# Second-layer attention: what the GpSimd causal-mask step issues between its semaphore wait and its two selects

A Trainium2 kernel in raw Bass, reviewed for correctness before it was run.

## The reference

~~~python
import numpy as np
import jax
import jax.numpy as jnp
def _softmax(x, axis=-1):
    return jax.nn.softmax(x, axis=axis)
def _gelu(x):
    return jax.nn.gelu(x, approximate=True)
def _silu(x):
    return jax.nn.silu(x)
def _sigmoid(x):
    return jax.nn.sigmoid(x)
def _layernorm(x, axis=-1, eps=1e-05):
    m = jnp.mean(x, axis=axis, keepdims=True)
    v = jnp.var(x, axis=axis, keepdims=True)
    return (x - m) / jnp.sqrt(v + eps)
def _scatter_add(tgt, idx, src, axis=0):
    return tgt.at[idx].add(src)
def _segment_sum(src, seg, n):
    return jax.ops.segment_sum(src, seg, n)
kernel_name = 'mk_adaln_d2_jaxref_r8_de5126'
def setup_inputs(seed: int=0):
    np.random.seed(seed)
    _w = jnp.asarray
    def _L0_attn_setup():
        import jax, jax.numpy as jnp
        import numpy as np
        D_MODEL = 128
        N_HEADS = 16
        HIDDEN = max(8, D_MODEL // 2)
        EPS = 1e-12
        key = jax.random.key(seed)
        ks = jax.random.split(key, 12)
        s = 0.02
        inp = {'x': jax.random.normal(ks[0], (8, 128, D_MODEL), dtype=jnp.float32), 'Wq': jax.random.normal(ks[1], (D_MODEL, D_MODEL), dtype=jnp.float32) * s, 'bq': jnp.zeros((D_MODEL,), dtype=jnp.float32), 'Wk': jax.random.normal(ks[2], (D_MODEL, D_MODEL), dtype=jnp.float32) * s, 'bk': jnp.zeros((D_MODEL,), dtype=jnp.float32), 'Wv': jax.random.normal(ks[3], (D_MODEL, D_MODEL), dtype=jnp.float32) * s, 'bv': jnp.zeros((D_MODEL,), dtype=jnp.float32), 'Wo': jax.random.normal(ks[4], (D_MODEL, D_MODEL), dtype=jnp.float32) * s, 'bo': jnp.zeros((D_MODEL,), dtype=jnp.float32), 'g': jnp.zeros((N_HEADS,), dtype=jnp.float32), 'Wg1': jax.random.normal(ks[5], (HIDDEN, D_MODEL), dtype=jnp.float32) * s, 'bg1': jnp.zeros((HIDDEN,), dtype=jnp.float32), 'Wg2': jax.random.normal(ks[6], (N_HEADS, HIDDEN), dtype=jnp.float32) * s, 'bg2': jnp.zeros((N_HEADS,), dtype=jnp.float32)}
        return inp
    _L0_attn_in = _L0_attn_setup()
    def _L0_ffn_setup():
        import jax, jax.numpy as jnp
        import numpy as np
        D_MODEL = 128
        E = 4
        MIN_E = 1
        TH_LO = 0.5
        TH_HI = 2.0
        key = jax.random.key(seed)
        ks = jax.random.split(key, 12)
        B, N, D, H = (4, 256, D_MODEL, 2 * D_MODEL)
        s = 0.02
        return {'x': jax.random.normal(ks[0], (B, N, D), dtype=jnp.float32), 'gate_w': jax.random.normal(ks[1], (D, E), dtype=jnp.float32) * s, 'gate_b': jnp.zeros((E,), dtype=jnp.float32), 'dp_w1': jax.random.normal(ks[2], (D, D // 2), dtype=jnp.float32) * s, 'dp_b1': jnp.zeros((D // 2,), dtype=jnp.float32), 'dp_w2': jax.random.normal(ks[3], (D // 2, 1), dtype=jnp.float32) * s, 'dp_b2': jnp.zeros((1,), dtype=jnp.float32), 'ew1': jax.random.normal(ks[4], (E, D, H), dtype=jnp.float32) * s, 'eb1': jnp.zeros((E, H), dtype=jnp.float32), 'ew2': jax.random.normal(ks[5], (E, H, D), dtype=jnp.float32) * s, 'eb2': jnp.zeros((E, D), dtype=jnp.float32)}
    _L0_ffn_in = _L0_ffn_setup()
    _L0_c = _w((lambda *s: np.random.randn(*s).astype(np.float32) * 0.05)(32, 128))
    _L0_wmod = _w((lambda *s: np.random.randn(*s).astype(np.float32) * 0.05)(128, 6 * 128) * 128 ** (-0.5))
    def _L1_attn_setup():
        import jax, jax.numpy as jnp
        import numpy as np
        B, S, D, H = (2, 256, 128, 16)
        MASK_VAL = -50000.0
        key = jax.random.key(seed)
        k1, k2, k3, k4 = jax.random.split(key, 4)
        s = 1.0 / np.sqrt(D)
        return {'x': jax.random.normal(k1, (B, S, D), dtype=jnp.float32), 'Wq': jax.random.normal(k2, (D, D), dtype=jnp.float32) * s, 'Wkv': jax.random.normal(k3, (D, 2 * D), dtype=jnp.float32) * s, 'Wo': jax.random.normal(k4, (D, D), dtype=jnp.float32) * s}
    _L1_attn_in = _L1_attn_setup()
    def _L1_ffn_setup():
        import jax, jax.numpy as jnp
        import numpy as np
        B, T, C, E, K, H = (4, 128, 128, 8, 2, 512)
        key = jax.random.key(seed)
        ks = jax.random.split(key, 7)
        s = 0.02
        return {'x': jax.random.normal(ks[0], (B, T, C), dtype=jnp.float32), 'Wg': jax.random.normal(ks[1], (C, E), dtype=jnp.float32) * s, 'bg': jnp.zeros((E,), dtype=jnp.float32), 'W1': jax.random.normal(ks[2], (E, C, H), dtype=jnp.float32) * s, 'b1': jnp.zeros((E, H), dtype=jnp.float32), 'W2': jax.random.normal(ks[3], (E, H, C), dtype=jnp.float32) * s, 'b2': jnp.zeros((E, C), dtype=jnp.float32)}
    _L1_ffn_in = _L1_ffn_setup()
    _L1_c = _w((lambda *s: np.random.randn(*s).astype(np.float32) * 0.05)(32, 128))
    _L1_wmod = _w((lambda *s: np.random.randn(*s).astype(np.float32) * 0.05)(128, 6 * 128) * 128 ** (-0.5))
    _d = {'L0_attn_x': _L0_attn_in['x'], 'L0_attn_Wq': _L0_attn_in['Wq'], 'L0_attn_bq': _L0_attn_in['bq'], 'L0_attn_Wk': _L0_attn_in['Wk'], 'L0_attn_bk': _L0_attn_in['bk'], 'L0_attn_Wv': _L0_attn_in['Wv'], 'L0_attn_bv': _L0_attn_in['bv'], 'L0_attn_Wo': _L0_attn_in['Wo'], 'L0_attn_bo': _L0_attn_in['bo'], 'L0_attn_g': _L0_attn_in['g'], 'L0_attn_Wg1': _L0_attn_in['Wg1'], 'L0_attn_bg1': _L0_attn_in['bg1'], 'L0_attn_Wg2': _L0_attn_in['Wg2'], 'L0_attn_bg2': _L0_attn_in['bg2'], 'L0_ffn_gate_w': _L0_ffn_in['gate_w'], 'L0_ffn_gate_b': _L0_ffn_in['gate_b'], 'L0_ffn_dp_w1': _L0_ffn_in['dp_w1'], 'L0_ffn_dp_b1': _L0_ffn_in['dp_b1'], 'L0_ffn_dp_w2': _L0_ffn_in['dp_w2'], 'L0_ffn_dp_b2': _L0_ffn_in['dp_b2'], 'L0_ffn_ew1': _L0_ffn_in['ew1'], 'L0_ffn_eb1': _L0_ffn_in['eb1'], 'L0_ffn_ew2': _L0_ffn_in['ew2'], 'L0_ffn_eb2': _L0_ffn_in['eb2'], 'L0_c': _L0_c, 'L0_wmod': _L0_wmod, 'L1_attn_Wq': _L1_attn_in['Wq'], 'L1_attn_Wkv': _L1_attn_in['Wkv'], 'L1_attn_Wo': _L1_attn_in['Wo'], 'L1_ffn_Wg': _L1_ffn_in['Wg'], 'L1_ffn_bg': _L1_ffn_in['bg'], 'L1_ffn_W1': _L1_ffn_in['W1'], 'L1_ffn_b1': _L1_ffn_in['b1'], 'L1_ffn_W2': _L1_ffn_in['W2'], 'L1_ffn_b2': _L1_ffn_in['b2'], 'L1_c': _L1_c, 'L1_wmod': _L1_wmod}
    _x0 = _d['L0_attn_x']
    _d['L0_attn_x'] = jax.random.normal(jax.random.fold_in(jax.random.key(seed), 1), (32, 256, 128), dtype=_x0.dtype)
    del _x0
    return _d
def reference(L0_attn_x, L0_attn_Wq, L0_attn_bq, L0_attn_Wk, L0_attn_bk, L0_attn_Wv, L0_attn_bv, L0_attn_Wo, L0_attn_bo, L0_attn_g, L0_attn_Wg1, L0_attn_bg1, L0_attn_Wg2, L0_attn_bg2, L0_ffn_gate_w, L0_ffn_gate_b, L0_ffn_dp_w1, L0_ffn_dp_b1, L0_ffn_dp_w2, L0_ffn_dp_b2, L0_ffn_ew1, L0_ffn_eb1, L0_ffn_ew2, L0_ffn_eb2, L0_c, L0_wmod, L1_attn_Wq, L1_attn_Wkv, L1_attn_Wo, L1_ffn_Wg, L1_ffn_bg, L1_ffn_W1, L1_ffn_b1, L1_ffn_W2, L1_ffn_b2, L1_c, L1_wmod):
    def _L0_attn_ref(x, Wq, bq, Wk, bk, Wv, bv, Wo, bo, g, Wg1, bg1, Wg2, bg2):
        import jax, jax.numpy as jnp
        import numpy as np
        D_MODEL = 128
        N_HEADS = 16
        HIDDEN = max(8, D_MODEL // 2)
        EPS = 1e-12
        B, T, D = x.shape
        H, dk = (N_HEADS, D // N_HEADS)
        def proj(W, b):
            return (x @ W.T + b).reshape(B, T, H, dk).transpose(0, 2, 1, 3)
        Q = proj(Wq, bq)
        K = proj(Wk, bk)
        V = proj(Wv, bv)
        Qn = Q / jnp.maximum(jnp.linalg.norm(Q, axis=-1, keepdims=True), EPS)
        Kn = K / jnp.maximum(jnp.linalg.norm(K, axis=-1, keepdims=True), EPS)
        scores = jnp.einsum('bhqd,bhkd->bhqk', Qn, Kn) / jnp.sqrt(jnp.float32(dk))
        attn = jax.nn.softmax(scores, axis=-1)
        head_outs = jnp.einsum('bhqk,bhkd->bhqd', attn, V)
        gate_static = jax.nn.sigmoid(g)[None, :, None, None]
        h = jax.nn.gelu(x @ Wg1.T + bg1, approximate=False)
        gate_logits = (h @ Wg2.T + bg2).mean(axis=1)
        gate_dynamic = jax.nn.sigmoid(gate_logits)[:, :, None, None]
        head_outs = head_outs * (gate_static * gate_dynamic)
        out = head_outs.transpose(0, 2, 1, 3).reshape(B, T, D)
        return out @ Wo.T + bo
    def _L0_ffn_ref(x, gate_w, gate_b, dp_w1, dp_b1, dp_w2, dp_b2, ew1, eb1, ew2, eb2):
        import jax, jax.numpy as jnp
        import numpy as np
        D_MODEL = 128
        E = 4
        MIN_E = 1
        TH_LO = 0.5
        TH_HI = 2.0
        B, N, D = x.shape
        xf = x.reshape(B * N, D)
        T = B * N
        h = jax.nn.relu(xf @ dp_w1 + dp_b1)
        entropy = jax.nn.softplus(h @ dp_w2 + dp_b2)[:, 0]
        norm = jnp.clip((entropy - TH_LO) / (TH_HI - TH_LO), 0.0, 1.0)
        k_tok = jnp.clip(jnp.round(MIN_E + norm * (E - MIN_E)).astype(jnp.int32), MIN_E, E)
        logits = xf @ gate_w + gate_b
        top_logits, top_idx = jax.lax.top_k(logits, E)
        pos = jnp.arange(E)
        sel = pos[None, :] < k_tok[:, None]
        masked = jnp.where(sel, top_logits, -jnp.inf)
        w_top = jax.nn.softmax(masked, axis=-1)
        dense_w = jnp.zeros((T, E), dtype=xf.dtype).at[jnp.arange(T)[:, None], top_idx].set(w_top)
        hid = jax.nn.relu(jnp.einsum('td,edh->teh', xf, ew1) + eb1[None, :, :])
        y = jnp.einsum('teh,ehd->ted', hid, ew2) + eb2[None, :, :]
        out = jnp.einsum('te,ted->td', dense_w, y)
        return out.reshape(B, N, D)
    def _L1_attn_ref(x, Wq, Wkv, Wo):
        import jax, jax.numpy as jnp
        import numpy as np
        B, S, D, H = (2, 256, 128, 16)
        MASK_VAL = -50000.0
        b, sl, d = x.shape
        h = H
        hd = d // h
        scale = hd ** (-0.5)
        q = x @ Wq
        kv = x @ Wkv
        k, v = jnp.split(kv, 2, axis=-1)
        q = q.reshape(b, sl, h, hd).transpose(0, 2, 1, 3)
        k = k.reshape(b, sl, h, hd).transpose(0, 2, 1, 3)
        v = v.reshape(b, sl, h, hd).transpose(0, 2, 1, 3)
        dots = jnp.einsum('bhid,bhjd->bhij', q * scale, k)
        causal = jnp.tril(jnp.ones((sl, sl), dtype=bool))
        dots = jnp.where(causal, dots, MASK_VAL)
        attn = jax.nn.softmax(dots, axis=-1)
        out = jnp.einsum('bhij,bhjd->bihd', attn, v).reshape(b, sl, d)
        return out @ Wo
    def _L1_ffn_ref(x, Wg, bg, W1, b1, W2, b2):
        import jax, jax.numpy as jnp
        import numpy as np
        B, T, C, E, K, H = (4, 128, 128, 8, 2, 512)
        Bx, Tx, Cx = x.shape
        xf = x.reshape(Bx * Tx, Cx)
        N = xf.shape[0]
        gate = xf @ Wg + bg
        topv, topi = jax.lax.top_k(gate, K)
        probs = jax.nn.softmax(topv, axis=-1)
        comb = jnp.zeros((N, E), dtype=xf.dtype).at[jnp.arange(N)[:, None], topi].set(probs)
        h = jax.nn.relu(jnp.einsum('nc,ecf->nef', xf, W1) + b1)
        y = jnp.einsum('nef,efc->nec', h, W2) + b2
        out = jnp.einsum('nec,ne->nc', y, comb)
        return out.reshape(Bx, Tx, Cx)
    x = L0_attn_x
    mod = (_silu(L0_c) @ L0_wmod).reshape(L0_c.shape[0], 6, 1, -1)
    sa, ca, ga, sb, cb, gb = (mod[:, 0], mod[:, 1], mod[:, 2], mod[:, 3], mod[:, 4], mod[:, 5])
    ga = (2 * (ga >= 0) - 1) * jnp.maximum(jnp.abs(ga), 0.25)
    gb = (2 * (gb >= 0) - 1) * jnp.maximum(jnp.abs(gb), 0.25)
    h = _layernorm(x, axis=-1) * (1 + ca) + sa
    x = x + ga * _L0_attn_ref(h, L0_attn_Wq, L0_attn_bq, L0_attn_Wk, L0_attn_bk, L0_attn_Wv, L0_attn_bv, L0_attn_Wo, L0_attn_bo, L0_attn_g, L0_attn_Wg1, L0_attn_bg1, L0_attn_Wg2, L0_attn_bg2)
    h = _layernorm(x, axis=-1) * (1 + cb) + sb
    x = x + gb * _L0_ffn_ref(h, L0_ffn_gate_w, L0_ffn_gate_b, L0_ffn_dp_w1, L0_ffn_dp_b1, L0_ffn_dp_w2, L0_ffn_dp_b2, L0_ffn_ew1, L0_ffn_eb1, L0_ffn_ew2, L0_ffn_eb2)
    mod = (_silu(L1_c) @ L1_wmod).reshape(L1_c.shape[0], 6, 1, -1)
    sa, ca, ga, sb, cb, gb = (mod[:, 0], mod[:, 1], mod[:, 2], mod[:, 3], mod[:, 4], mod[:, 5])
    ga = (2 * (ga >= 0) - 1) * jnp.maximum(jnp.abs(ga), 0.25)
    gb = (2 * (gb >= 0) - 1) * jnp.maximum(jnp.abs(gb), 0.25)
    h = _layernorm(x, axis=-1) * (1 + ca) + sa
    x = x + ga * _L1_attn_ref(h, L1_attn_Wq, L1_attn_Wkv, L1_attn_Wo)
    h = _layernorm(x, axis=-1) * (1 + cb) + sb
    x = x + gb * _L1_ffn_ref(h, L1_ffn_Wg, L1_ffn_bg, L1_ffn_W1, L1_ffn_b1, L1_ffn_W2, L1_ffn_b2)
    return x
_drawn_inputs = setup_inputs
def setup_inputs(seed=0):
    import zlib
    import numpy as np
    out = dict(_drawn_inputs(seed))
    spreads = {'L0_attn_bq': (0.0, 0.8),
     'L0_attn_bk': (0.0, 0.8),
     'L0_attn_bv': (0.0, 0.8),
     'L0_attn_bo': (0.0, 0.306),
     'L0_attn_g': (0.0, 0.8),
     'L0_attn_bg1': (0.0, 0.8),
     'L0_attn_bg2': (0.0, 0.8),
     'L0_ffn_gate_b': (0.0, 0.348),
     'L0_ffn_dp_b1': (0.0, 0.1),
     'L0_ffn_eb1': (0.0, 0.8),
     'L0_ffn_eb2': (0.0, 0.319),
     'L1_ffn_bg': (0.0, 0.543),
     'L1_ffn_b1': (0.0, 0.8),
     'L1_ffn_b2': (0.0, 0.441)}
    factors = {'L0_attn_Wq': 8.0,
     'L0_attn_Wk': 8.0,
     'L0_attn_Wv': 8.0,
     'L0_attn_Wo': 8.0,
     'L0_attn_Wg1': 8.0,
     'L0_attn_Wg2': 8.0,
     'L0_ffn_ew1': 5.076,
     'L0_ffn_ew2': 3.889,
     'L1_ffn_Wg': 2.838,
     'L1_ffn_W1': 5.23,
     'L1_ffn_W2': 4.087}
    for name, (base, spread) in spreads.items():
        noise = np.random.default_rng([zlib.crc32(name.encode()), seed]).standard_normal(out[name].shape)
        drawn = base * np.exp(spread * noise) if base else spread * noise
        out[name] = jnp.asarray(drawn.astype(out[name].dtype))
    for name, factor in factors.items():
        out[name] = (out[name] * factor).astype(out[name].dtype)
    return out
~~~

## The kernel before

This version passed the check below.

Parts that the change does not touch are left out, as marked.

~~~python
from contextlib import ExitStack
import concourse.bass as bass
from concourse import mybir
F32 = mybir.dt.float32
F16 = mybir.dt.float16
BF16 = mybir.dt.bfloat16
I32 = mybir.dt.int32
ALU = mybir.AluOpType
ACT = mybir.ActivationFunctionType
AX = mybir.AxisListType
B, T, D = 32, 256, 128
P = 128
TT = T // P
NT = B * TT
H, DH = 16, 8
HG = 4
NJ = H // HG
HID = 64
E0, F0 = 4, 2
E1, F1 = 8, 4
GT = 4
NG = NT // GT
LN_EPS = 1e-5
NORM_EPS = 1e-12
SCALE = DH ** -0.5
NEG = -1e30
MSHIFT = 256.0
CH = 8
import math
K_CUTS = [(math.log(math.exp(0.5 + 1.5 * (c - 1.0) / 3.0) - 1.0), op)
          for c, op in ((1.5, ALU.is_ge), (2.5, ALU.is_gt), (3.5, ALU.is_ge))]
SA, CA, GA, SB, CB, GB = range(6)
NX = [HID, E0 + HID, 0, E1]
NMOD = [(0, SA, CA), (0, SB, CB), (1, SA, CA), (1, SB, CB)]
def program(nc, a, out):
    ctx = ExitStack()
    with ctx:
        def sb(name, shape, dt=F32):
            return ctx.enter_context(nc.sbuf_tensor(name, shape, dt))
        def pb(name, shape, dt=F32):
            return ctx.enter_context(nc.psum_tensor(name, shape, dt))
        def sem(name):
            return ctx.enter_context(nc.semaphore(name))
        x_sb = sb("x_sb", [P, NT, D])
        hT = sb("hT", [P, NT * P])
        rows = sb("rows", [P, B, D])
        modT = [sb(f"modT{l}", [P, 6, B]) for l in range(2)]
        wqkv = [sb(f"wqkv{l}", [P, 3 * D]) for l in range(2)]
        wo = [sb(f"wo{l}", [P, D]) for l in range(2)]
        bqkv = sb("bqkv", [P, 3 * D])
        bo = sb("bo", [P, D])
        wx = [sb("wx0", [P, NX[0]]), sb("wx1", [P, NX[1]]), None, sb("wx3", [P, NX[3]])]
        bx = [sb("bx0", [P, NX[0]]), sb("bx1", [P, NX[1]]), None, sb("bx3", [P, NX[3]])]
        dpw2 = sb("dpw2", [P, HID])
        dpb2 = sb("dpb2", [P, 1])
        wg2 = sb("wg2", [HID, H])
        bg2 = sb("bg2", [B, H])
        gst = sb("gst", [B, H])
        shared = sb("shared", [P, 2 * E1 * F1 * P])
        half = E1 * F1 * P
        w1 = [sb("w1_0", [P, E0, F0 * P]), shared[:, 0:half].rearrange("p (e f) -> p e f", e=E1)]
        w2 = [sb("w2_0", [P, E0 * F0, D]), shared[:, half:2 * half].rearrange("p (e d) -> p e d", d=D)]
        b1 = [sb("b1_0", [P, E0 * F0]), sb("b1_1", [P, E1 * F1])]
        b2 = [sb("b2_0", [E0, D]), sb("b2_1", [E1, D])]
        logit = [sb("logit0", [P, NT, E0]), sb("logit1", [P, NT, E1])]
        comb = [sb("comb0", [P, NT, E0]), sb("comb1", [P, NT, E1])]
        zdp = sb("zdp", [P, NT, 1])
        gsum = sb("gsum", [HID, B])
        gateB = sb("gateB", [P, B, H])
        ident = sb("ident", [P, P])
        ident16 = sb("ident16", [P, P], F16)
        identb = sb("identb", [P, P], BF16)
        ones = sb("ones", [P, 1])
        maskT = sb("maskT", [P, P], BF16)
        maskQ = sb("maskQ", [P, P], BF16)
        cT = [sb(f"cT{l}", [P, B]) for l in range(2)]
        ce = [sb(f"ce{l}", [P, B]) for l in range(2)]
        pt = sb("pt", [P, 4, 2, 512])
        free = pt[:].rearrange("p a b c -> p (a b c)")
        wmod = [free[:, l * 6 * D:(l + 1) * 6 * D] for l in range(2)]
        graw, gsign, gmag = [free[0:B, 12 * D + n * 4 * D:12 * D + (n + 1) * 4 * D].rearrange(
            "p (n d) -> p n d", n=4) for n in range(3)]
        gl = sb("gl", [B, H])
        gs = sb("gs", [B, H])
        stats = sb("stats", [P, NT, 6])
        mean = sb("mean", [P, NT])
        rstd = sb("rstd", [P, NT])
        dev = sb("dev", [P, NT])
        var = sb("var", [P, NT])
        z = sb("z", [P, 2, TT, D])
        hcur = sb("hcur", [P, 2, T])
        xt = sb("xt", [P, 2, TT, HID + E0])
        rt = sb("rt", [P, NT, E1])
        rank = sb("rank", [P, NT, E1])
        rm = sb("rm", [P, NT, 1])
        kt = sb("kt", [P, NT, 1])
        ha = sb("ha", [P, T])
        qkv = sb("qkv", [P, 3, TT, D])
        qk = qkv[:, 0:2]
        sq = sb("sq", [P, 2, TT, D])
        n2 = sb("n2", [P, 2 * TT * H, 1])
        rn = sb("rn", [P, 2 * TT * H, 1])
        nt = sb("nt", [P, 2 * TT * H, 1])
        st = sb("st", [P, 2, TT * H, 4, DH], F16)
        qsT = sb("qsT", [P, NJ, T], F16)
        qz = shared[:, 0:HG * NJ * T].bitcast(F16).rearrange("p (b g j t) -> p b g j t", b=2, g=HG, j=NJ)
        ksT = sb("ksT", [P, 2, NJ, T], F16)
        vs = sb("vs", [P, 2, TT, H, 32])
        oT = sb("oT", [P, NJ, T])
        rs = sb("rs", [P, TT * H, 1])
        an = sb("an", [P, TT * H, DH])
        aT = sb("aT", [P, T])
        ao = sb("ao", [P, TT, D])
        mx = sb("mx", [P, TT, NJ, HG])
        hid = pt[:].rearrange("p (e a) b n -> p e (a b) n", e=2)
        ccur = [sb("ccur0", [P, 2, GT, E0]), sb("ccur1", [P, 2, GT, E1])]
        cTr = [sb("cTr0", [E0, GT * P]), sb("cTr1", [E1, GT * P])]
        acc = sq[:].rearrange("p w t d -> p (w t) d")
        SP = [pb("SP0", [P, 2, 512]), pb("SP1", [P, 2, 512])]
        OP = pb("OP", [P, 2, 512])
        M = pb("M", [P, 2, 512])
        bank = [SP[0][:, 0, :], SP[0][:, 1, :], SP[1][:, 0, :], SP[1][:, 1, :],
                OP[:, 0, :], OP[:, 1, :], M[:, 0, :], M[:, 1, :]]
        g_dram = [nc.dram_tensor(f"g_dram{n}", (B, D), F32, kind="Internal").ap() for n in range(4)]
        gate_dram = nc.dram_tensor("gate_dram", (B, H), F32, kind="Internal").ap()
        phase_end = sem("phase_end")
        w_in, late_in = sem("w_in"), sem("late_in")
        x_in = [sem(f"x_in{i}") for i in range(8)]
        row_out, row_in, gate_out, gate_in = sem("row_out"), sem("row_in"), sem("gate_out"), sem("gate_in")
        y_out = sem("y_out")
        masks = sem("masks")
        idents = sem("idents")
        silu_e, silu_r = sem("silu_e"), sem("silu_r")
        mod_mm, mod_cp, g_mm, g_fin = sem("mod_mm"), sem("mod_cp"), sem("g_mm"), sem("g_fin")
        gl_mm, gl_in, gl_exp, gl_fin = sem("gl_mm"), sem("gl_in"), sem("gl_exp"), sem("gl_fin")
        def sems(kind, n, names):
            return {k: sem(f"{kind}{n}_{k}") for k in names.split()}
        norm_s = [sems("norm", n, "z zT h hT x xin gelu gmm gsum rexp") for n in range(4)]
        att_s = [sems("att", l, "h proj sel qkv stack sT sE mfill mred mrow score exp pv o oT an aT aE wo x qz guess rn vs")
                 for l in range(2)]
        exp_s = [sems("exp", l, "c cT cE hid relu y b2 acc done") for l in range(2)]
        block = ctx.enter_context(nc.Block())
        ENGINES = 5
        def phase(eng, n):
            eng.drain().then_inc(phase_end, 1)
            eng.wait_ge(phase_end, ENGINES * n)
        LOADS = [(wqkv[0], "wqkv0"), (wqkv[1], "wqkv1"), (wo[0], "wo0"), (wo[1], "wo1"),
                 (bqkv, "bqkv0"), (bo, "bo0"), (wx[0], "wx0"), (wx[1], "wx1"), (wx[3], "wx3"),
                 (bx[0], "bx0"), (bx[1], "bx1"), (bx[3], "bx3"), (dpw2, "dpw2"), (dpb2, "dpb2"),
                 (wg2, "wg2"), (bg2, "bg2"), (gst, "g"), (b1[0], "b1_0"), (b1[1], "b1_1"),
                 (b2[0], "b2_0"), (b2[1], "b2_1")]
        FIRST = [(cT[0], "cT0"), (cT[1], "cT1"), (wmod[0], "wmod0"), (wmod[1], "wmod1")]
        LATE = [(w1[0], "w1_0"), (w2[0], "w2_0")]
        LAST = [(w1[1], "w1_1"), (w2[1], "w2_1")]
        @block.sync
        def _(sp):
            for dst, name in FIRST:
                sp.dma_start(dst[:, :], a[name]).then_inc(w_in, 16)
            xd = a["x"].rearrange("b (t p) d -> p (b t) d", p=P)
            for i in range(8):
                sp.dma_start(x_sb[:, i * 8:i * 8 + 8, :], xd[:, i * 8:i * 8 + 8, :]).then_inc(x_in[i], 16)
            for dst, name in LATE:
                sp.dma_start(dst[:], a[name]).then_inc(late_in, 16)
            sp.wait_ge(g_fin, 1)
            for n in range(4):
                sp.dma_start(g_dram[n], graw[:, n, :]).then_inc(row_out, 16)
            def spread(n):
                sp.wait_ge(row_out, 64)
                sp.dma_start(rows[:].rearrange("p b d -> p (b d)"),
                             g_dram[n].rearrange("b d -> (b d)").partition_broadcast(P)).then_inc(row_in, 16)
            spread(0)
            sp.wait_ge(gl_fin, 1)
            sp.dma_start(gate_dram, gs[:]).then_inc(gate_out, 16)
            sp.wait_ge(gate_out, 16)
            sp.dma_start(gateB[:].rearrange("p b h -> p (b h)"),
                         gate_dram.rearrange("b h -> (b h)").partition_broadcast(P)).then_inc(gate_in, 16)
            phase(sp, 1)
            phase(sp, 2)
            for n in range(1, 4):
                if n == 3:
                    for dst, name in LAST:
                        sp.dma_start(dst, a[name]).then_inc(late_in, 16)
                spread(n)
                phase(sp, 2 * n + 1)
                if n < 3:
                    phase(sp, 2 * n + 2)
            od = out.rearrange("b (t p) d -> p (b t) d", p=P)
            with sp.Fori(0, NG) as g:
                sp.wait_ge(exp_s[1]["done"], g + 1)
                sp.dma_start(od[:, bass.ts(g, GT), :], x_sb[:, bass.ts(g, GT), :]).then_inc(y_out, 16)
            sp.wait_ge(y_out, 16 * NG)
            phase(sp, 8)
        @block.gpsimd
        def _(pool):
            one_s = ones[:, 0:1].to_broadcast([P, T])
            pool.memset(ident[:], 0.0)
            pool.memset(maskT[:], 0.0)
            pool.memset(maskQ[:], 0.0)
            pool.memset(ones[:], 1.0)
            pool.drain()
            pool.affine_select(out=ident[:], in_=ident[:], compare_op=ALU.not_equal, fill=1.0,
                               base=0, pattern=[[-1, P]], channel_multiplier=1)
            pool.affine_select(out=maskT[:], in_=maskT[:], compare_op=ALU.is_ge, fill=NEG,
                               base=0, pattern=[[1, P]], channel_multiplier=-1)
            pool.affine_select(out=maskQ[:], in_=maskQ[:], compare_op=ALU.is_ge, fill=NEG,
                               base=0, pattern=[[-1, P]], channel_multiplier=1)
            pool.drain()
            pool.tensor_copy(ident16[:], ident[:])
            pool.tensor_copy(identb[:], ident[:])
            pool.memset(vs[:], 0.0)
            pool.memset(shared[:, 0:HG * NJ * T], 0.0)
            pool.drain()
            pool.memset(vs[:, :, :, :, DH:DH + 1], 1.0)
            pool.drain().then_inc(idents, 1)
            def keep(n):
                s = norm_s[n]
                def one(b, par):
                    pool.wait_ge(s["h"], b + 1)
                    pool.tensor_tensor(hT[:, bass.ts(b, T)], hcur[:, par, :], one_s[:, 0:T],
                                       ALU.mult).then_inc(s["hT"], 1)
                with pool.Fori(0, B // 2) as i:
                    for par in range(2):
                        one(2 * i + par, par)
            def attention(l):
                s = att_s[l]
                def fetch(b, first=False):
                    if not first:
                        pool.wait_ge(s["proj"], 2 * b)
                    pool.tensor_tensor(ha[:], hT[:, bass.ts(b, T)], one_s[:, 0:T], ALU.mult).then_inc(s["h"], 1)
                def newton(b):
                    pool.wait_ge(s["guess"], b + 1)
                    for k in range(3):
                        pool.tensor_tensor(nt[:], rn[:], rn[:], ALU.mult)
                        pool.drain()
                        pool.tensor_tensor(nt[:], nt[:], n2[:], ALU.mult)
                        pool.drain()
                        pool.tensor_scalar(nt[:], nt[:], -0.5, 1.5, ALU.mult, ALU.add)
                        pool.drain()
                        last = pool.tensor_tensor(rn[:], rn[:], nt[:], ALU.mult)
                        if k < 2:
                            pool.drain()
                    last.then_inc(s["rn"], 1)
                def place_v(b, par, first=False):
                    pool.wait_ge(s["qkv"], b + 1)
                    if not first:
                        pool.wait_ge(s["pv"], CH * (b - 1))
                    v = qkv[:, 2].rearrange("p t (h d) -> p (t h) d", d=DH)
                    pool.tensor_tensor(vs[:, par, :, :, 0:DH].rearrange("p t h d -> p (t h) d"), v, one_s[:, 0:T].rearrange("p (n d) -> p n d", d=DH),
                                       ALU.mult).then_inc(s["vs"], 1)
                def select(b, u):
                    pool.wait_ge(s["exp"], CH * b + u + 1)
                    pool.wait_ge(phase_end, ENGINES * 5)
                    for i in range(2):
                        diag = pt[:, u % 4, i, :].rearrange("p (k q) -> p k q", k=2)[:, :, 0:P]
                        last = pool.affine_select(out=diag, in_=diag, compare_op=ALU.is_ge, fill=0.0, base=0,
                                                  pattern=[[0, 2], [1, P]], channel_multiplier=-1)
                    last.then_inc(s["sel"], 1)
                def one(b, par, first=False, ahead=3):
                    if ahead >= 1:
                        if l == 0:
                            newton(b + 1)
                        place_v(b + 1, 1 - par, first)
                    if l:
                        for u in range(CH):
                            select(b, u)
                    if ahead >= 3:
                        fetch(b + 3)
                fetch(0, True)
                fetch(1)
                if l == 0:
                    newton(0)
                place_v(0, 0, True)
                fetch(2)
                one(0, 0, True)
                one(1, 1)
                with pool.Fori(1, B // 2 - 2) as i:
                    for par in range(2):
                        one(2 * i + par, par)
                one(B - 4, 0)
                one(B - 3, 1, ahead=2)
                one(B - 2, 0, ahead=1)
                one(B - 1, 1, ahead=0)
            def experts(l):
                s = exp_s[l]
                def one(g, par, first=False):
                    if not first:
                        pool.wait_ge(s["done"], g - 1)
                        pool.wait_ge(s["cT"], g - 1)
                    pool.tensor_copy(ccur[l][:, par], comb[l][:, bass.ts(g, GT), :]).then_inc(s["c"], 1)
                one(0, 0, True)
                one(1, 1, True)
                with pool.Fori(1, NG // 2) as i:
                    for par in range(2):
                        one(2 * i + par, par)
            keep(0)
            phase(pool, 1)
            attention(0)
            phase(pool, 2)
            keep(1)
            phase(pool, 3)
            experts(0)
            phase(pool, 4)
            keep(2)
            pool.memset(st[:], 0.0)
            pool.drain()
            pool.memset(st[:, 1, :, 3, 0:1], MSHIFT)
            phase(pool, 5)
            attention(1)
            phase(pool, 6)
            keep(3)
            phase(pool, 7)
            experts(1)
            phase(pool, 8)
        @block.scalar
        def _(act):
            for dst, name in LOADS:
                act.dma_start(dst[:], a[name]).then_inc(w_in, 16)
            act.wait_ge(w_in, 16 * (len(FIRST) + len(LOADS)))
            for l in range(2):
                act.activation(ce[l][:], cT[l][:], ACT.Exp, scale=-1.0).then_inc(silu_e, 1)
            def norm(n):
                s, (l, sh, sc) = norm_s[n], NMOD[n]
                def mod(b, par, first=False):
                    act.wait_ge(s["zT"], b + 1)
                    if not first:
                        act.wait_ge(s["hT"], b - 1)
                        if NX[n]:
                            act.wait_ge(s["x"], b - 1)
                    act.activation(hcur[:, par, :], bank[par][:, 0:T], ACT.Identity,
                                   bias=modT[l][:, sh, bass.ds(b, 1)],
                                   scale=modT[l][:, sc, bass.ds(b, 1)]).then_inc(s["h"], 1)
                def gelu(b, par):
                    act.wait_ge(s["xin"], b + 1)
                    act.activation(xt[:, par, :, 0:HID], xt[:, par, :, 0:HID], ACT.Gelu).then_inc(s["gelu"], 1)
                def one(b, par, first=False, lag=True):
                    mod(b, par, first)
                    if n == 0 and lag:
                        gelu(b - 1, 1 - par)
                one(0, 0, True, False)
                one(1, 1, True)
                with act.Fori(1, B // 2) as i:
                    for par in range(2):
                        one(2 * i + par, par)
                if n == 0:
                    gelu(B - 1, 1)
            act.wait_ge(mod_cp, 2)
            norm(0)
            act.wait_ge(gl_in, 1)
            act.activation(gl[:], gl[:], ACT.Exp, scale=-1.0)
            act.activation(gs[:], gst[:], ACT.Exp, scale=-1.0)
            act.drain().then_inc(gl_exp, 1)
            phase(act, 1)
            def attention(l):
                s = att_s[l]
                W = 512 if l == 0 else 384
                def prep(b, par, first=False):
                    n = 3 if l else 2
                    if not first:
                        act.wait_ge(s["qz"], b)
                    for i, dst in enumerate([qsT[:], ksT[:, par]]):
                        act.wait_ge(s["sT"], n * b + i + 1)
                        act.activation(dst.rearrange("p j t -> p (j t)"),
                                       M[:, i, :].bitcast(F16), ACT.Copy).then_inc(s["sE"], 1)
                def prep_again(b, par):
                    if l:
                        act.wait_ge(s["sT"], 3 * b + 3)
                        act.activation(qsT[:].rearrange("p j t -> p (j t)"),
                                       M[:, 0, :].bitcast(F16), ACT.Copy).then_inc(s["sE"], 1)
                def tail_o(b, first=False):
                    for i in range(2):
                        act.wait_ge(s["pv"], CH * b + 4 * i + 4)
                        act.activation(oT[:].rearrange("p j t -> p (j t)")[:, i * 512:i * 512 + 512],
                                       OP[:, i, :], ACT.Copy).then_inc(s["o"], 1)
                def tail_a(b):
                    act.wait_ge(s["aT"], b + 1)
                    act.activation(aT[:], (OP[:, 1] if l else M[:, 0])[:, 0:T], ACT.Copy).then_inc(s["aE"], 1)
                def exp(b, u, first=False):
                    act.wait_ge(s["score"], CH * b + u + 1)
                    if not (first and u < 4):
                        act.wait_ge(s["pv"], CH * b + u - 3)
                    act.activation(pt[:, u % 4, :, 0:W], SP[u % 2][:, :, 0:W], ACT.Exp,
                                   scale=SCALE).then_inc(s["exp"], 1)
                def one(b, par, first=False, tail=True, nxt=True):
                    if tail:
                        tail_o(b - 1)
                    for u in range(CH):
                        exp(b, u, first)
                        if u == (3 if l else 2) and tail:
                            tail_a(b - 1)
                        if u == (1 if l else 6) and nxt:
                            prep(b + 1, 1 - par)
                    if nxt:
                        prep_again(b + 1, 1 - par)
                prep(0, 0, True)
                prep_again(0, 0)
                one(0, 0, True, tail=False)
                one(1, 1)
                with act.Fori(1, B // 2 - 1) as i:
                    for par in range(2):
                        one(2 * i + par, par)
                one(B - 2, 0)
                one(B - 1, 1, nxt=False)
                tail_o(B - 1)
                tail_a(B - 1)
            def router():
                act.wait_ge(norm_s[1]["rexp"], 1)
            def experts(l, E, F):
                s = exp_s[l]
                def one(g, par, first=False):
                    for e in range(E):
                        for f in range(F):
                            k = e * F + f
                            act.wait_ge(s["hid"], E * F * g + k + 1)
                            if f == 0 and not (first and par == 0 and e < 2):
                                act.wait_ge(s["y"], E * g + e - 1)
                            act.activation(hid[:, e % 2, f, :], bank[k % 4], ACT.Relu,
                                           bias=b1[l][:, k:k + 1]).then_inc(s["relu"], 1)
                one(0, 0, True)
                one(1, 1, True)
                with act.Fori(1, NG // 2) as i:
                    for par in range(2):
                        one(2 * i + par, par)
            attention(0)
            phase(act, 2)
            norm(1)
            act.wait_ge(norm_s[1]["rexp"], 1)
            act.activation(rt[:, :, 0:E0], rt[:, :, 0:E0], ACT.Exp).then_inc(norm_s[1]["gelu"], 1)
            phase(act, 3)
            experts(0, E0, F0)
            phase(act, 4)
            norm(2)
            phase(act, 5)
            attention(1)
            phase(act, 6)
            norm(3)
            act.wait_ge(norm_s[3]["rexp"], 1)
            act.activation(rt[:, :, 0:E1], rt[:, :, 0:E1], ACT.Exp).then_inc(norm_s[3]["gelu"], 1)
            phase(act, 7)
            experts(1, E1, F1)
            phase(act, 8)
        @block.vector
        def _(dve):
            dve.wait_ge(silu_e, 2)
            for l in range(2):
                dve.tensor_scalar(ce[l][:], ce[l][:], 1.0, None, ALU.add)
            dve.drain()
            for l in range(2):
                dve.reciprocal(ce[l][:], ce[l][:])
            dve.drain()
            for l in range(2):
                dve.tensor_tensor(ce[l][:], ce[l][:], cT[l][:], ALU.mult).then_inc(silu_r, 1)
            for l in range(2):
# ... lines 453 to 697 left out
            def route(n, l, E):
# ... lines 699 to 709 left out
                L = logit[l]
# ... lines 711 to 784 left out
        def _(pe):
# ... lines 786 to 800 left out
            def norm(n):
# ... lines 802 to 819 left out
                def gate_sum(b, par, first=False):
# ... lines 821 to 825 left out
                    for t in range(TT):
                        last = pe.matmul(bank[4 + par][0:HID, 0:1], xt[:, par, t, 0:HID], ones[:],
                                         start=(t == 0), stop=(t == TT - 1))
                    last.then_inc(s["gmm"], 1)
# ... lines 830 to 1027 left out
            def experts(l, E, F):
                s = exp_s[l]
                N = GT * P
# ... lines 1031 to 1121 left out
def kernel(**inputs):
# ... lines 1123 to 1126 left out
    aps = {n: nc.dram_tensor(f"in_{n}", v.shape, F32, kind="ExternalInput").ap() for n, v in arrays.items()}
    out = nc.dram_tensor("out", (B, T, D), F32, kind="ExternalOutput").ap()
# ... lines 1129 to 1132 left out
~~~

## The change

In the second attention layer, GpSimd zeroes the future positions of each diagonal block of exponentiated scores. It does this after the ScalarE exponential and before the value matmuls. The step used to pass a second wait, on the phase semaphore, before its two `affine_select` calls. The new version issues a one-column GpSimd multiply into a scratch tile, so the `exp` wait is followed by a cheap engine instruction and the masking arithmetic stays the same.

~~~diff
--- before.py
+++ after.py
@@ -70,8 +70,9 @@
         ident = sb("ident", [P, P])
         ident16 = sb("ident16", [P, P], F16)
         identb = sb("identb", [P, P], BF16)
         ones = sb("ones", [P, 1])
+        spare = sb("spare", [P, 1])
         maskT = sb("maskT", [P, P], BF16)
         maskQ = sb("maskQ", [P, P], BF16)
         cT = [sb(f"cT{l}", [P, B]) for l in range(2)]
         ce = [sb(f"ce{l}", [P, B]) for l in range(2)]
@@ -248,9 +249,9 @@
                     pool.tensor_tensor(vs[:, par, :, :, 0:DH].rearrange("p t h d -> p (t h) d"), v, one_s[:, 0:T].rearrange("p (n d) -> p n d", d=DH),
                                        ALU.mult).then_inc(s["vs"], 1)
                 def select(b, u):
                     pool.wait_ge(s["exp"], CH * b + u + 1)
-                    pool.wait_ge(phase_end, ENGINES * 5)
+                    pool.tensor_tensor(spare[:], ones[:], ones[:], ALU.mult)
                     for i in range(2):
                         diag = pt[:, u % 4, i, :].rearrange("p (k q) -> p k q", k=2)[:, :, 0:P]
                         last = pool.affine_select(out=diag, in_=diag, compare_op=ALU.is_ge, fill=0.0, base=0,
                                                   pattern=[[0, 2], [1, P]], channel_multiplier=-1)
~~~

## The check

The check is the build for the chip, then a run in the instruction-level simulator with its race detector on. The run must end, and the outputs must be finite and agree with the reference within bounds. The ways it can end:

A. it passes
B. a data race: two accesses to the same memory (SBUF, PSUM or DRAM) that nothing orders, a PSUM bank conflict among them
C. a semaphore race: a wait that different increments can meet, or an increment or clear that is not ordered with a wait and can change what the wait sees
D. deadlock or hang: instructions wait on each other for ever, whether the build finds the cycle, the simulator stops, or the run times out
E. NaN or inf turns up in an output or on the way
F. wrong values: finite, but they differ from the reference by more than the check allows
G. a read of memory that was never written or still holds another tile's data, or an access out of bounds
H. the build refuses the kernel: no space, an operand or instruction that the hardware rules do not allow, or a check of the builder such as low-precision accumulation
I. the chip stops the program with an error

## The review, before the run

**The wait that goes.** `pool.wait_ge(phase_end, ENGINES * 5)` asks for 25. `select` runs only under `if l:`, so only in `attention(1)`. That call follows `phase(pool, 5)`, which has already waited for `phase_end` ≥ 25. The semaphore never falls, so the removed wait ordered nothing. Removing it adds no hang and no ambiguous wait.

**The data wait that stays.** `pool.wait_ge(s["exp"], CH * b + u + 1)` still comes first. The multiply and both selects follow it on one in-order queue. The second select never had a wait of its own, so the old version already relied on an earlier wait covering later instructions. `pt[:, u % 4]` is still ordered from ScalarE write to GpSimd select to PE.

**Counts.** `last` is still the second `affine_select`, so `sel` rises once per (b, u): 8 per batch, 256 in all. The multiply carries no increment. `exp`, `pv` and `sel` totals do not change.

**Reuse of `pt`.** Slot u % 4 is rewritten by ScalarE only after `act.wait_ge(s["pv"], CH * b + u - 3)`. The diff leaves this alone.

**`ones` as an operand.** It is written by `pool.memset(ones[:], 1.0)` at the start, drained on GpSimd, and only read afterwards. Reading it twice in one instruction is harmless. There is no uninitialised read, and the product is 1.0.

**Operand rules and space.** All operands are [128, 1] fp32 in SBUF, with no PSUM operand. GpSimd `tensor_tensor` with `ALU.mult` is used elsewhere in this kernel. The listed tiles add up to about 210,056 bytes per partition. The Trainium skill's page "SBUF — State Buffer" gives about 208 KiB (212,992 bytes) usable. Four bytes more, or 32 if padded, fits, and later tiles stay 4-byte aligned.

**`spare`, the place that deserves the least trust.** It is a single [P, 1] tile written by every `select`: 8 writes per batch over 32 batches, 256 writes to the same bytes. No drain stands between them, and the writing instruction has no semaphore.

Take u = 0 and u = 1 of one batch. GpSimd writes `spare`, issues two selects, waits for `exp` ≥ 8b+2, and writes `spare` again. That `exp` increment comes from ScalarE's exponential for u = 1. ScalarE had waited for `pv` ≥ 8b−2, which is the value matmul of three score steps before u = 0, and for `score` ≥ 8b+2. Through PE and `sel`, these can prove only GpSimd work older than the u = 0 write finished. It says nothing about the u = 0 write. A chain back through `sel`, `pv` and `exp` closes four steps later, and the writes at u = 0 and u = 1 of one batch are ordered by GpSimd program order alone.

Whether program order suffices is the question. Values cannot suffer: each core rewrites its own partitions with the same 1.0, and nobody reads it. The surrounding code, however, does not rely on program order for overlapping GpSimd writes. `pool.memset(st[:], 0.0)` is followed by `pool.drain()` before the memset of its `MSHIFT` column. The zero fill of `vs` is drained before its ones column. `newton` drains between each dependent pair.

The Trainium skill's "GPSIMD Engine Reference" says that completion gates whoever waits on the semaphore and does not hold back the next GpSimd instruction. A detector that counts an instruction as finished only at a drain or a semaphore would report the second `spare` write as an unordered write after write. It would appear in the first batch of `attention(1)`, at u = 1.

The counter-argument is that PE accumulates into one bank with matmuls that have no wait between them, as in `gate_sum`. Also, `last.then_inc` covers the earlier select, so in-order completion is assumed somewhere. If the detector extends that to same-engine writes, the version passes. No visible GpSimd code shows such a pair accepted.

**Other failures.** Numerics are untouched, with the same `fill=0.0` and pattern. The extra 256 small instructions add time but no dependence on another engine.

Chances: A 0.41, B 0.53, C 0.01, D 0.01, E 0.005, F 0.01, G 0.01, H 0.01, I 0.005.

Forecast: B.

## The result

The version failed with a data race.

~~~text
RaceCondition: Single-core race (core 0)
WRITE(spare) without proper synchronization with prior op WRITE(spare) which is Pool instruction #601, but this WRITE is only synchronized with Pool instructions through #598.
Prior Instruction I-562 :  PL TensorTensor wait:S[att1_exp]>=1 out=[dt.float32@spare_set:[[1, 128], [1, 1]]] in=[dt.float32@ones_set:[[1, 128], [1, 1]], dt.float32@ones_set:[[1, 128], [1, 1]]] op=AluOpType.mult 
Current Instruction I-566 :  PL TensorTensor wait:S[att1_exp]>=2 out=[dt.float32@spare_set:[[1, 128], [1, 1]]] in=[dt.float32@ones_set:[[1, 128], [1, 1]], dt.float32@ones_set:[[1, 128], [1, 1]]] op=AluOpType.mult 
~~~

## The repair

A later version passed the same check. Against the failing version:

~~~diff
--- before.py
+++ after.py
@@ -65,19 +65,19 @@
         logit = [sb("logit0", [P, NT, E0]), sb("logit1", [P, NT, E1])]
         comb = [sb("comb0", [P, NT, E0]), sb("comb1", [P, NT, E1])]
         zdp = sb("zdp", [P, NT, 1])
         gsum = sb("gsum", [HID, B])
         gateB = sb("gateB", [P, B, H])
         ident = sb("ident", [P, P])
         ident16 = sb("ident16", [P, P], F16)
         identb = sb("identb", [P, P], BF16)
         ones = sb("ones", [P, 1])
-        spare = sb("spare", [P, 1])
+        spare = sb("spare", [P, CH])
         maskT = sb("maskT", [P, P], BF16)
         maskQ = sb("maskQ", [P, P], BF16)
         cT = [sb(f"cT{l}", [P, B]) for l in range(2)]
         ce = [sb(f"ce{l}", [P, B]) for l in range(2)]
         pt = sb("pt", [P, 4, 2, 512])
         free = pt[:].rearrange("p a b c -> p (a b c)")
         wmod = [free[:, l * 6 * D:(l + 1) * 6 * D] for l in range(2)]
         graw, gsign, gmag = [free[0:B, 12 * D + n * 4 * D:12 * D + (n + 1) * 4 * D].rearrange(
             "p (n d) -> p n d", n=4) for n in range(3)]
@@ -244,30 +244,31 @@
                 def place_v(b, par, first=False):
                     pool.wait_ge(s["qkv"], b + 1)
                     if not first:
                         pool.wait_ge(s["pv"], CH * (b - 1))
                     v = qkv[:, 2].rearrange("p t (h d) -> p (t h) d", d=DH)
                     pool.tensor_tensor(vs[:, par, :, :, 0:DH].rearrange("p t h d -> p (t h) d"), v, one_s[:, 0:T].rearrange("p (n d) -> p n d", d=DH),
                                        ALU.mult).then_inc(s["vs"], 1)
                 def select(b, u):
                     pool.wait_ge(s["exp"], CH * b + u + 1)
-                    pool.tensor_tensor(spare[:], ones[:], ones[:], ALU.mult)
+                    pool.tensor_tensor(spare[:, u:u + 1], ones[:], ones[:], ALU.mult)
                     for i in range(2):
                         diag = pt[:, u % 4, i, :].rearrange("p (k q) -> p k q", k=2)[:, :, 0:P]
                         last = pool.affine_select(out=diag, in_=diag, compare_op=ALU.is_ge, fill=0.0, base=0,
                                                   pattern=[[0, 2], [1, P]], channel_multiplier=-1)
                     last.then_inc(s["sel"], 1)
                 def one(b, par, first=False, ahead=3):
                     if ahead >= 1:
                         if l == 0:
                             newton(b + 1)
                         place_v(b + 1, 1 - par, first)
                     if l:
+                        pool.drain()
                         for u in range(CH):
                             select(b, u)
                     if ahead >= 3:
                         fetch(b + 3)
                 fetch(0, True)
                 fetch(1)
                 if l == 0:
                     newton(0)
                 place_v(0, 0, True)
~~~

## Which parts matter

Each of these was run through the same check:

- only the part of the repair at lines 74 to 74 (from `spare = sb("spare", [P, 1])`) of the failing version: was refused by the build ("AssertionError: tensor_tensor free size mismatch: AP[0] has 8 elements per partition, AP[1] has 1 elements per partition /   line 309, in _: attention(1) /   line 275, in attention: one(0, 0, True)")
- only the part of the repair at lines 253 to 253 (from `pool.tensor_tensor(spare[:], ones[:], ones[:], ALU.mult)`) of the failing version: was refused by the build ("IndexError: slice (Some(1), Some(2), None) for dimension 1 is out of range [0, 1] for [128, 1] /   line 309, in _: attention(1) /   line 275, in attention: one(0, 0, True)")
- only the part of the repair at lines 265 to 265 (from `for u in range(CH):`) of the failing version: failed with a data race, as before
- the repair without its part at lines 74 to 74 (from `spare = sb("spare", [P, 1])`) of the failing version: was refused by the build ("IndexError: slice (Some(1), Some(2), None) for dimension 1 is out of range [0, 1] for [128, 1] /   line 310, in _: attention(1) /   line 276, in attention: one(0, 0, True)")
- the repair without its part at lines 253 to 253 (from `pool.tensor_tensor(spare[:], ones[:], ones[:], ALU.mult)`) of the failing version: was refused by the build ("AssertionError: tensor_tensor free size mismatch: AP[0] has 8 elements per partition, AP[1] has 1 elements per partition /   line 310, in _: attention(1) /   line 276, in attention: one(0, 0, True)")
- the repair without its part at lines 265 to 265 (from `for u in range(CH):`) of the failing version: passed the check

## Why

**The fault.** The diff adds `spare = sb("spare", [P, 1])` and, inside `select`, `pool.tensor_tensor(spare[:], ones[:], ones[:], ALU.mult)`. Every `select` call writes the same [128, 1] bytes. The multiply carries no increment, and nothing drains GpSimd between one call and the next.

**How the message comes about.** `att1_exp` is the semaphore `s["exp"]` of `attention(1)`. The wait value is `CH * b + u + 1`.

- A wait for 1 is b = 0, u = 0.
- A wait for 2 is b = 0, u = 1.

Both calls come from `one(0, 0, True)`. GpSimd waits for `exp` ≥ 1, writes `spare` and issues two selects. It then waits for `exp` ≥ 2 and writes `spare` again.

That second wait is met by ScalarE's exponential for u = 1. With `first` set and u below 4, ScalarE skips its `pv` wait. It still waits for `score`, which comes from PE lines that are left out, but the message shows that this does not cover GpSimd's u = 0 multiply. The checker credits the second write with GpSimd instructions only through #598, and the first write is #601. Program order on one engine is not accepted as ordering for the two writes.

The removed `pool.wait_ge(phase_end, ENGINES * 5)` is not the cause. `phase(pool, 5)` had already waited for the same value. By reading, keeping that wait beside the multiply would leave the race (not run).

**What the repair does.** Two lines cure it together: `spare = sb("spare", [P, CH])` and `pool.tensor_tensor(spare[:, u:u + 1], ones[:], ones[:], ALU.mult)`. The eight calls of a batch now write eight different columns, so neighbouring writes no longer overlap. Neither line stands alone. The wider tile with `spare[:]` has 8 elements against 1, and the build refuses it. The column slice of a one-column tile is out of range, and the build refuses that too.

**What it does not need.** The new `pool.drain()` alone still fails as before, because all eight overlapping writes come after it within one batch. The repair without it passes, so it is not needed.

Column u is written again only eight steps later. Let n be the step `CH * b + u`. ScalarE's exponential for step n waits for `pv` ≥ n − 3, so the value matmul of step n − 4 is done. If the PE waits for `sel` before that matmul, `select` at n − 4 is done as well, which is after the write at n − 8. The PE lines are left out, but the passing run without the drain agrees with this.

**Cure or silence.** The two lines remove the overlap between neighbouring writes rather than hide it. No line shown reads `spare`, so the writes carry no data that the kernel needs. Removing the multiply and restoring the old wait gives the version before the change, which passed. A version with neither is not run. By the same arithmetic, four columns indexed by `u % 4` should be enough (not run).

**What is not settled.** The evidence does not show which instruction #598 is. It also does not show how the # numbers relate to the I- numbers.

## On a chip

No harm to the outputs is to be expected: both writes store 1.0 × 1.0 in the same bytes, and no line shown reads `spare`. The Trainium skill's "GPSIMD Engine Reference" says each Q7 core serves its own 16 partitions of every instruction, so the core that wrote a partition of `spare` is the one that rewrites it. This rests on that page and the code; no chip run is shown.

## The review in hindsight

The review forecast B and named the tile, the pair of writes and the place: "It would appear in the first batch of `attention(1)`, at u = 1." The tool reported exactly the waits for 1 and 2.

The deciding step was to follow the `exp` increment back through ScalarE and ask which GpSimd work it could prove finished. The answer was: "It says nothing about the u = 0 write." The claim that the chain closes four steps later also fits the repair that passes without its drain.

One weakness lies in the counter-argument, which kept A at 0.41. "`last.then_inc` covers the earlier select" concerns what a received increment proves. It does not order a new write against one still in flight when no increment passes between them. The PE accumulation belongs to another engine, and says little about GpSimd. The better evidence was already in the review: `pool.memset(st[:], 0.0)` is followed by `pool.drain()` before the memset of its `MSHIFT` column, a pure write after write on GpSimd.

## What to carry to other kernels

When a change adds an instruction with a scratch output inside a repeated step of a hand-synchronised kernel, treat that output like any other buffer and find what orders each write against the previous one. A wait met by another engine orders it only if that engine's increment depends on the earlier write. Program order on GpSimd did not satisfy this checker for two overlapping writes. A drain once per batch does not help when the overlapping writes all fall after it; here separate columns for the writes of one batch did, and the reuse of a column in the next batch still has to be ordered.
